# A change to a kernel

A Trainium2 kernel in raw Bass. Each change is traced through the code before it is run; then its result is given, and at the end why.

## The inputs

From the reference program:

~~~python
kernel_name = 'mk_prb_d1_jaxref_r8_3d9be5'
~~~

The reference program's inputs, by name, type and shape:

~~~text
L0_attn_x: float32 [16, 256, 128]
L0_attn_Wq: float32 [8, 8]
L0_attn_Wk: float32 [8, 8]
L0_attn_Wv: float32 [8, 8]
L0_ffn_gate_w: float32 [128, 16]
L0_ffn_gate_b: float32 [16]
L0_ffn_w1: float32 [16, 128, 176]
L0_ffn_b1: float32 [16, 176]
L0_ffn_w3: float32 [16, 128, 176]
L0_ffn_b3: float32 [16, 176]
L0_ffn_w2: float32 [16, 176, 128]
L0_ffn_b2: float32 [16, 128]
L0_ffn_sw1: float32 [128, 352]
L0_ffn_sb1: float32 [352]
L0_ffn_sw3: float32 [128, 352]
L0_ffn_sb3: float32 [352]
L0_ffn_sw2: float32 [352, 128]
L0_ffn_sb2: float32 [128]
~~~

## The kernel

This version passes the check below. Parts that the changes do not touch are left out, as marked.

~~~python
import concourse.bass as bass
from concourse import mybir
from contextlib import ExitStack
ALU = mybir.AluOpType
ACT = mybir.ActivationFunctionType
AX = mybir.AxisListType
F32 = mybir.dt.float32
F32R = mybir.dt.float32r
BF16 = mybir.dt.bfloat16
I32 = mybir.dt.int32
U32 = mybir.dt.uint32
P = 128
C, T = 16, 256
N = C * T
NT = N // P
GT = 4
NG = NT // GT
GW = GT * P
QT = 2 * GT
POOLED = (4, 5)
HT = NT // 2
H, D = 16, 8
NE, F = 16, 176
FH = F // 2
FP = 96
SP3 = 112
F2 = 2 * F
SF = 352
SCH = [(0, 128), (128, 128), (256, 96)]
NB = len(SCH)
NS = (2 * N + NE * (P - 1)) // P
UN = 20
FULL = 17
HELD = 4
EHELD = 8
NP = (NS + 1) // 2
UP_BANK = (0, 2)
X_BANK, AT_BANK, DN_BANK = (2, 5), (7, 4), 6
ROW = P + 16
TOK, CWT = P + 1, P + 2
RS = N // P + 1
ND = NS - 2 * N // P
NSL = NE * RS + ND
NZ = NE + ND
CL, NC = 2, NT // 2
YX = 8
DONE = (HT, HT + 8, HT + 12, HT + 14, NT)
LV = len(DONE) + 1
TAIL = tuple((c, 2) for c in range(0, C - 2, 2)) + ((C - 2, 1), (C - 1, 1))
LOOP_ADDS = (0, 1, 2, 3, 4)
TAIL_PE = 5
TAIL_DVE = (6, 7, 8)
ADD_AT = tuple(range(64, 84))
COVER = tuple((2 * t * P + NE * (P - 1)) // P for t in DONE)
FETCH = {67: (0,), 69: (1,), 71: (2,), 73: (3,)}
FINAL = {6: 3, 7: 4, 8: 5}
LOOPED = 60
NW = 11
KEPT = 5
WP = P - 1
EARLY = ((2, 3), (5, 6))
EG = 7
G_BANK = (4, 7)
PACE_UP = {0: 4, 1: 5, 4: 6, 14: 8, 18: 9, 20: 10, 23: 11, 25: 12, 27: 13, 42: 16, 43: 17, 48: 18, 49: 19, 54: 20, 56: 21, 58: 22, 59: 23, 62: 24}
PACE_Y = {12: 1, 17: 2, 22: 3, 28: 4, 29: 5, 34: 6, 35: 7, 37: 8}
PACE_Z = {10: 1, 16: 2, 39: 4, 46: 5, 52: 6}
EPS = 1e-5
BIG = 3.0e38
WQ = NE * F2 // NW
NBIAS = NE * F2
K_ID, K_BLK, K_U, K_ONE = 0, 128, 256, 384
K_REV = 512
K_SLOT = K_REV + NE
K_EOFF = K_SLOT + 1
K_TOK = K_EOFF + NE
K_TOK2 = K_TOK + NT
K_PAD = K_TOK2 + NT
K_RND = K_PAD + NZ
K_STEP = K_RND + LV * NE
K_GW = K_STEP + LV * NE
K_GB = K_GW + NE
K_SB = K_GB + NE
K_HL = K_SB + 2 * NB
K_FIN = K_HL + NE
K_FINB = K_FIN + UN
KW = K_FINB + UN
WARM = 9
NY = 2 * N + NZ * P
class Chain:
    def __init__(self, eng, sem):
        self.eng, self.sem, self.base, self.n = eng, sem, 0, 0
    def did(self, ins):
        ins.then_inc(self.sem, 1)
        self.n += 1
    def sync(self, ins=None):
        if ins is not None:
            self.did(ins)
        self.eng.wait_ge(self.sem, self.base + self.n)
    def turn(self, start, it, per):
        self.base, self.n = start + it * per, 0
    def after(self, total):
        self.base, self.n = 0, total
def build(nc, d):
    ctx = ExitStack()
    with ctx:
        def sb(name, shape, dt=F32):
            return ctx.enter_context(nc.sbuf_tensor(name, shape, dt))
        def sem(name):
            return ctx.enter_context(nc.semaphore(name))
        xslot = nc.dram_tensor("xslot", (NSL * P, ROW), F32).ap()
        ydram = nc.dram_tensor("ydram", (NY, P), F32).ap()
        vdram = nc.dram_tensor("vdram", (1, C * P), F32).ap()
        bdram = nc.dram_tensor("bdram", (2, NBIAS), F32).ap()
        wdram = nc.dram_tensor("wdram", (1, NBIAS), F32).ap()
        kc = sb("kc", [P, KW])
        lbf = sb("lbf", [P, P], BF16)
        obf = sb("obf", [P, P], BF16)
        X = sb("X", [P, NT, P])
        XR = sb("XR", [P, NT, ROW])
        xnT = sb("xnT", [P, N])
        prod = sb("prod", [P, 2, GW])
        st = sb("st", [P, NT, 6])
        mv = sb("mv", [P, NT, 2])
        rstd = sb("rstd", [P, NT])
        eps = sb("eps", [P, 2])
        eob = sb("eob", [2, NE], BF16)
        fzb = sb("fzb", [P, NZ * ROW])
        fz = fzb[:]
        xsum = sb("xsum", [P, C])
        wbd = sb("wbd", [P, 3, P])
        mbd = sb("mbd", [P, P])
        sw13 = sb("sw13", [P, 2 * SF])
        sw1, sw3 = sw13[:, 0:SF], sw13[:, SF:2 * SF]
        sw2 = sb("sw2", [P, NB, P])
        gw, gb = kc[:, K_GW:K_GW + NE], kc[0:1, K_GB:K_GB + NE]
        sbc = kc[:, K_SB:K_SB + 2 * NB].rearrange("p (c k) -> p c k", k=2)
        fw = sb("fw", [P, NE * (F2 + 2 * P)])
        w13 = fw[:, 0:NE * F2]
        w2 = fw[0:FP, NE * F2:NE * (F2 + 2 * P)]
        braw = sb("braw", [P, NBIAS // P])
        wneg = sb("wneg", [P, NBIAS // P])
        bhi = sb("bhi", [P, NBIAS // P], F32R)
        blo = sb("blo", [P, NBIAS // P], F32R)
        w13h = sb("w13h", [P, NE * F2], F32R)
        w13l = sb("w13l", [P, NE * F2], F32R)
        rxh = sb("rxh", [P, 4, P], F32R)
        rxl = sb("rxl", [P, 4, P], F32R)
        sc = sb("sc", [P, NT * H])
        sd = sb("sd", [P, C, 2 * H])
        pr = sc[:].rearrange("p (c r) -> p c r", c=C)
        ap = sd[:].rearrange("p (k c) r -> p k (c r)", k=2)
        alt = sb("alt", [P, NT, 2])
        mbf = sb("mbf", [P, 2, NE, HT], BF16)
        cum = sb("cum", [P, 2, NE, HT], BF16)
        gate = sb("gate", [P, 8, NT * NE])
        lg, ex, lg2, m1, m2, eq = (gate[:, k].rearrange("p (t e) -> p t e", e=NE) for k in range(6))
        keep = gate[:, 7, 0:NE * HT].rearrange("p (e t) -> p e t", t=HT)
        Vb = gate[:, 0:4].rearrange("p k w -> p (k w)").rearrange("p (c e) -> p c e", c=C)
        sm = sb("sm", [P, 8, NT])
        se = gate[:, 6, 0:3 * LV * NE].rearrange("p (k w) -> p k w", k=3)
        mxa = sb("mxa", [P, 2 * H])
        ntl = sb("ntl", [P, LV * NE], I32)
        idx = sb("idx", [P, 2, NT], I32)
        ge = gate[0:NS, 5, 0:3 * LV * NE].rearrange("p (k w) -> p k w", k=3)
        sz = sb("sz", [P, LV * NE])
        slf = sb("slf", [NS, 2])
        emi = sb("emi", [2, NS], I32)
        padr = sb("padr", [1, NE], I32)
        fin = sb("fin", [1, len(FINAL) * UN], I32)
        finf = sb("finf", [1, len(FINAL) * UN])
        sS = sb("sS", [P, 2, NB, GW])
        sG = w13l[:].bitcast(F32)[:, 0:2 * NB * GW].rearrange("p (b c w) -> p b c w", b=2, c=NB)
        vS = sb("vS", [C, P])
        def landing(c, w):
            flat, n = (XR[:].rearrange("p t r -> p (t r)"), c) if c < YX else (xnT, c - YX)
            return flat[:, n * 2 * CL * P:(n + w) * 2 * CL * P].rearrange("p (t k e) -> p t k e", k=2, e=P)
        RX = fw[:, 0:UN * ROW].rearrange("p (u r) -> p u r", r=ROW)
        prod_w = prod[:].rearrange("p b w -> p (b w)")
        sg = prod_w[:, 2 * P:2 * P + 4 * F].rearrange("p (b w) -> p b w", b=4)
        ra = sS[:, 0].rearrange("p c w -> p (c w)")[:, 0:4 * F].rearrange("p (b w) -> p b w", b=4)
        yb = fw[:, UN * ROW:UN * (ROW + P)].rearrange("p (u e) -> p u e", e=P)
        turned = sS[:, 1].rearrange("p c w -> p (c w)")[:, 0:8 * P]
        raT = turned[0:FH + 1].rearrange("p (b w) -> p b w", b=2)
        PS = ctx.enter_context(nc.psum_tensor("PS", [P, 8, 512], F32))
        MX, MX2, R1, R2, SUM, CW1, CW2 = range(7)
        ident = kc[:, K_ID:K_ID + P]
        rev_b = kc[:, K_REV:K_REV + NE].rearrange("p (a e) -> p a e", a=1).to_broadcast([P, HT, NE])
        def over_e(col):
            return col.rearrange("p (t a) -> p t a", a=1).to_broadcast([P, HT, NE])
        l_x = [sem(f"l_x{g}") for g in range(NG)]
        l_kc, l_ws, l_sw, l_s2, l_w2, l_b = (sem(n) for n in ("l_kc", "l_ws", "l_sw", "l_s2", "l_w2", "l_b"))
        cd, ca, cp = sem("cd"), sem("ca"), sem("cp")
# ... lines 193 to 197 left out
        s_cum, s_tot, s_rk, s_em, s_idx, s_cw, s_pad, s_sl, s_slt = (
            sem(n) for n in ("s_cum", "s_tot", "s_rk", "s_em", "s_idx", "s_cw", "s_pad", "s_sl", "s_slt"))
        s_up, s_sg, s_si, s_sm, s_z, s_za = (sem(n) for n in ("s_up", "s_sg", "s_si", "s_sm", "s_z", "s_za"))
        s_at, s_ax = sem("s_at"), sem("s_ax")
        k_s1, k_r1 = (sem(n) for n in ("k_s1", "k_r1"))
        d_sc = [[[sem(f"d_sc{k}{h}{q}") for q in range(2)] for h in range(2)] for k in range(2)]
        d_rx = [sem(f"d_rx{u}") for u in range(UN)]
        d_y = [sem(f"d_y{u}") for u in range(UN)]
        r_tp, r_xh, r_xl, r_up, r_sg, r_a, r_at, r_att, r_dn, r_y = (
            sem(n) for n in ("r_tp", "r_xh", "r_xl", "r_up", "r_sg", "r_a", "r_at", "r_att", "r_dn", "r_y"))
        d_yl = [sem(f"d_yl{i}") for i in range(len(TAIL))]
        d_o = sem("d_o")
# ... lines 210 to 219 left out
        def steps(run, between={}):
            for p in range(-1, NP + 2):
                if p in between:
                    between[p]()
                run(p)
        def has(p):
            return 0 <= p < NP
        def width(p):
            return min(2, NS - 2 * p)
        def ups(p, lo, hi):
            return PS[:, UP_BANK[p % 2]:UP_BANK[p % 2] + width(p), lo:hi]
        def x_bank(p):
            return PS[:, X_BANK[p > 0], 0:width(p) * P]
        block = ctx.enter_context(nc.Block(no_gpsimd_drain=True))
        @block.sync
        def _(sp):
            def load_x(g):
                sp.dma_start(X[:, g * GT:(g + 1) * GT, :].rearrange("p (c b) e -> p c (b e)", b=CL),
                             x_v[:, g * GT // CL:(g + 1) * GT // CL, :]).then_inc(l_x[g], 16)
# ... lines 239 to 244 left out
            sp.dma_start(sw13[:], d["sw13"]).then_inc(l_sw, 16)
            for g in range(4, NG):
                load_x(g)
            sp.dma_start(wbd[:].rearrange("p a b -> p (a b)"), d["wqk"]).then_inc(l_ws, 16)
# ... lines 249 to 279 left out
            def scattered(h):
                for k in range(2):
                    for q in range(2):
                        sp.wait_ge(d_sc[k][h][q], 16 * QT)
            held = [sp.alloc_register(f"slot{v}") for v in range(HELD)]
            def load(j, u, used):
                at = slice(j, j + 1) if isinstance(j, int) else bass.ds(j, 1)
                sp.reg_load(held[u % HELD], emi[1:2, at])
                if used is not None:
                    sp.wait_ge(d_y[u], 16 * used)
                sl = sp.snap(held[u % HELD], min_val=0, max_val=NSL - 1)
                sp.dma_start(RX[:, u, :], xs_v[bass.ds(sl, 1)].rearrange("s p r -> p (s r)")).then_inc(d_rx[u], 16)
# ... lines 292 to 305 left out
            def fetch(i):
                c, w = TAIL[i]
                sp.dma_start(landing(c, w), y_v[:, c * CL:(c + w) * CL, :, :]).then_inc(d_yl[i], 16)
# ... lines 309 to 323 left out
            def landed(i):
                for j in range(COVER[1], COVER[FINAL[i] - 1]):
                    sp.wait_ge(d_y[j % UN], last[i][j])
            def store_added(i):
                c, w = TAIL[i]
                sp.wait_ge(s_l2, 2 * LOOP_ADDS.index(i) + 2)
                sp.dma_start(out_v[:, c:c + w, :],
                             X[:, c * CL:(c + w) * CL, :].rearrange("p (c b) e -> p c (b e)", b=CL)).then_inc(d_o, 16)
# ... lines 332 to 348 left out
        def _(pool):
            ch = Chain(pool, cp)
            def gate():
                pool.sem_inc(p_gate, 1)
# ... lines 353 to 402 left out
            for p in range(NP):
                pool.wait_ge(r_y, p + 1)
                for j in range(2 * p, 2 * p + width(p)):
                    v = j % UN
                    gate()
                    pool.indirect_dma_start(ydram, bass.IndirectOffsetOnAxis(ap=RX[:, v, TOK:TOK + 1].bitcast(I32), axis=0),
                                            yb[:, v, :], None).then_inc(d_y[v], 16)
        @block.vector
        def _(dve):
            ch = Chain(dve, cd)
            def stats(g):
                dve.wait_ge(l_x[g], 16)
                for t in range(g * GT, (g + 1) * GT):
                    ins = dve.bn_stats(st[:, t, :], X[:, t, :])
                ch.sync(ins)
                for t in range(g * GT, (g + 1) * GT):
                    ins = dve.bn_aggr(mv[:, t, :], st[:, t, :])
                ins.then_inc(s_var, 1)
            def invert(q):
                dve.wait_ge(s_std, q + 1)
                v = rstd[:, q * QT:(q + 1) * QT]
                dve.reciprocal(v, v).then_inc(s_rs, 1)
            def norm(g):
                dve.wait_ge(s_rs, g // 2 + 1)
                for t in range(g * GT, (g + 1) * GT):
                    ins = dve.tensor_scalar(XR[:, t, 0:P], X[:, t, :], mv[:, t, 0:1], rstd[:, t:t + 1],
                                            ALU.subtract, ALU.mult)
                ins.then_inc(s_xn, 1)
            def half(h):
                return slice(h * HT, (h + 1) * HT)
            def flat(v, h):
                return v[:, half(h)].rearrange("p t e -> p (t e)")
            def first(h):
                v = half(h)
                at = PS[:, G_BANK[h], 0:HT * NE].rearrange("p (t e) -> p t e", e=NE)
                dve.wait_ge(s_gl, (h + 1) * NG // 2)
                ch.sync(dve.tensor_reduce(sm[:, MX, v], at, AX.X, ALU.max))
                dve.tensor_tensor(lg[:, v], at, over_e(sm[:, MX, v]), ALU.subtract).then_inc(s_dl, 1)
# ... lines 441 to 447 left out
            def second(h):
                v = half(h)
                dve.tensor_reduce(sm[:, MX2, v], lg2[:, v], AX.X, ALU.max).then_inc(s_m2, 1)
                dve.wait_ge(s_m2, h + 1)
                ch.sync(dve.tensor_tensor(eq[:, v], lg2[:, v], over_e(sm[:, MX2, v]), ALU.is_equal))
                ch.sync(dve.tensor_tensor(eq[:, v], eq[:, v], rev_b, ALU.mult))
            def third(h):
                v = half(h)
                ch.sync(dve.tensor_reduce(sm[:, R2, v], eq[:, v], AX.X, ALU.max))
                ch.sync(dve.tensor_tensor(m2[:, v], over_e(sm[:, R2, v]), rev_b, ALU.is_equal))
                ch.sync(dve.tensor_tensor(mbf[:, h], m1[:, v].rearrange("p t e -> p e t"),
                                          m2[:, v].rearrange("p t e -> p e t"), ALU.add))
            def weigh(h):
                v = half(h)
                dve.wait_ge(s_exg, 2 * h + 2)
                ch.sync(dve.tensor_reduce(sm[:, SUM, v], ex[:, v], AX.X, ALU.add))
                dve.reciprocal(XR[:, v, CWT:CWT + 1], sm[:, SUM, v].rearrange("p (t a) -> p t a", a=1)).then_inc(s_cw, 1)
                dve.wait_ge(s_cw, 2 * h + 1)
                dve.tensor_tensor(alt[:, v, 1:2], sm[:, CW2, v].rearrange("p (t a) -> p t a", a=1),
                                  XR[:, v, CWT:CWT + 1], ALU.mult).then_inc(s_cw, 1)
            def rank(h):
                dve.wait_ge(k_keep, 1)
                dve.tensor_tensor_scan(cum[:, h].rearrange("p e t -> p (e t)"), keep.rearrange("p e t -> p (e t)"),
                                       mbf[:, h].rearrange("p e t -> p (e t)"), 0.0, ALU.mult, ALU.add).then_inc(s_cum, 1)
            def index(k, h):
                v = half(h)
                m, r = ((m1, R1), (m2, R2))[k]
                dve.wait_ge(s_rk, h + 1)
                if k:
                    dve.wait_ge(s_idx, 2 * h + k)
                ch.sync(dve.tensor_tensor(eq[:, v], PS[:, 4, h * HT * NE:(h + 1) * HT * NE].rearrange("p (e t) -> p t e", e=NE),
                                          m[:, v], ALU.mult))
                dve.tensor_reduce(idx[:, k, v], eq[:, v], AX.X, ALU.max).then_inc(s_idx, 1)
# ... lines 481 to 532 left out
            def final_waits():
                reach = se[0:1, 1, :].rearrange("p (k e) -> p k e", e=NE)[:, LV - len(FINAL):LV, NE - 1:NE].to_broadcast([1, len(FINAL), UN])
                at = kc[0:1, K_FIN:K_FIN + UN].rearrange("p (a j) -> p a j", a=1).to_broadcast([1, len(FINAL), UN])
                base = kc[0:1, K_FINB:K_FINB + UN].rearrange("p (a j) -> p a j", a=1).to_broadcast([1, len(FINAL), UN])
                ch.sync(dve.tensor_tensor(finf[:].rearrange("p (k j) -> p k j", j=UN), reach, at, ALU.is_gt))
                dve.scalar_tensor_tensor(out=fin[:].rearrange("p (k j) -> p k j", j=UN),
                                         in0=finf[:].rearrange("p (k j) -> p k j", j=UN), scalar=16.0, in1=base,
                                         op0=ALU.mult, op1=ALU.add).then_inc(s_fin, 1)
            def slots():
                dve.wait_ge(s_slt, 1)
                dve.tensor_copy(emi[:], PS[0:2, 4, LV * NE:LV * NE + NS]).then_inc(s_em, 1)
            def gated(g, b):
                for c, (_, m) in enumerate(SCH):
                    dve.wait_ge(s_si, g * NB + c + 1)
                    for w in (slice(0, GW // 2), slice(GW // 2, GW)):
                        ins = dve.tensor_tensor(sS[0:m, b, c, w], sS[0:m, b, c, w], sG[0:m, b, c, w], ALU.mult)
                    ins.then_inc(s_sm, 1)
            def gated_up(g, c):
                m, k, b = SCH[c][1], (c + g) % 2, g % 2
                dve.wait_ge(s_sg, g * NB + c + 2 * NB + 1)
                dve.scalar_tensor_tensor(out=sS[0:m, b, c, :], in0=PS[0:m, 2 + k, :], scalar=sbc[0:m, c, 1:2],
                                         in1=sS[0:m, b, c, :], op0=ALU.add, op1=ALU.mult).then_inc(s_sm, 1)
            def add_z(g):
                dve.wait_ge(s_z, g + 1)
                v = X[:, g * GT:(g + 1) * GT, :].rearrange("p t e -> p (t e)")
                dve.tensor_tensor(v, PS[:, 5 if g < 2 else 4, :], v, ALU.add).then_inc(s_za, 1)
            def attend_product(g, k):
                c = g * 2 + k
                prv = pr[:, c, :].rearrange("p (b h) -> p b h", b=2).rearrange(
                    "p b (h a) -> p b h a", a=1).to_broadcast([P, 2, H, D])
                vbv = Vb[:, c:c + 1, :].rearrange("p a (h e) -> p a h e", h=H).to_broadcast([P, 2, H, D])
                return dve.tensor_tensor(ap[:, k, :].rearrange("p (b h e) -> p b h e", b=2, h=H), prv, vbv, ALU.mult)
            def attend_part(n):
                c = n // 2
                if n % 2 == 0:
                    if c >= 2:
                        dve.wait_ge(s_ax, c - 1)
                    attend_product(c // 2, c % 2).then_inc(s_at, 1)
                else:
                    dve.wait_ge(s_at, c + 1)
                    dve.wait_ge(s_za, c // 2 + 1)
                    v = X[:, c * CL:(c + 1) * CL, :].rearrange("p t e -> p (t e)")
                    dve.tensor_tensor(v, ap[:, c % 2, :], v, ALU.add).then_inc(s_ax, 1)
            def score(g):
                dve.wait_ge(s_y, g + 1)
                if g >= 2:
                    ch.sync()
                dve.tensor_tensor(prod[:, g % 2, :].rearrange("p (t e) -> p t e", t=GT),
                                  PS[:, 6 + g % 2, :].rearrange("p (t e) -> p t e", t=GT),
                                  XR[:, g * GT:(g + 1) * GT, 0:P], ALU.mult).then_inc(s_pr, 1)
            def tally(g):
                dve.wait_ge(s_pr, g + 1)
                ch.did(dve.tensor_reduce(sc[:, g * GT * H:(g + 1) * GT * H],
                                         prod[:, g % 2, :].rearrange("p (r d) -> p r d", d=D), AX.X, ALU.add))
            def split(q):
                dve.wait_ge(s_wh, q + 1)
                for at in (q * WQ, q * WQ + WQ // 2):
                    cols = slice(at, at + WQ // 2)
                    ins = dve.tensor_tensor(w13l[0:WP, cols], w13[0:WP, cols], w13h[0:WP, cols].bitcast(F32), ALU.subtract)
                ins.then_inc(s_wl, 1)
            def shift_scores():
                ch.sync()
                sc_v = sc[:].rearrange("p (c r) -> p c r", c=C)
                ch.sync(dve.tensor_reduce(mxa[:], sc_v.rearrange("p c r -> p r c"), AX.X, ALU.max))
                dve.tensor_tensor(sd[:], sc_v, mxa[:].rearrange("p (a r) -> p a r", a=1).to_broadcast([P, C, 2 * H]),
                                  ALU.subtract).then_inc(s_ds, 1)
            def shares():
                dve.wait_ge(s_exa, 1)
                ch.sync(dve.tensor_reduce(mxa[:], pr.rearrange("p c r -> p r c"), AX.X, ALU.add))
                ch.sync(dve.reciprocal(mxa[:], mxa[:]))
                ch.sync(dve.tensor_tensor(pr, pr,
                                          mxa[:].rearrange("p (a r) -> p a r", a=1).to_broadcast([P, C, 2 * H]), ALU.mult))
                dve.wait_ge(d_vb, 16)
            gated(0, 0)
            first(1)
            add_z(0)
            second(1)
            gated(1, 1)
            weigh(1)
            gated_up(2, 0)
            third(1)
            gated_up(2, 1)
            rank(1)
            add_z(1)
            score(0)
            index(0, 1)
            index(1, 1)
            tally(0)
            gated_up(2, 2)
            split(0)
            gated_up(3, 0)
            score(1)
            tally(1)
            gated_up(3, 1)
            split(1)
            score(2)
            slot_table()
            gated_up(3, 2)
            split(2)
            score(3)
            slots()
            final_waits()
            tally(2)
            score(4)
            tally(3)
            tally(4)
            split(3)
            add_z(2)
            gated_up(4, 0)
            gated_up(4, 1)
            score(5)
            score(6)
            tally(5)
            gated_up(4, 2)
            tally(6)
            score(7)
            tally(7)
            shift_scores()
            split(4)
            add_z(3)
            shares()
            gated_up(5, 0)
            gated_up(5, 1)
            split(5)
            add_z(4)
            gated_up(5, 2)
            split(6)
            gated_up(6, 0)
            split(7)
            gated_up(6, 1)
            gated_up(6, 2)
            split(8)
            add_z(5)
            gated_up(7, 0)
            gated_up(7, 1)
            split(9)
            gated_up(7, 2)
            split(10)
            dve.wait_ge(s_wl, NW)
            def run(p):
                if has(p + 1):
                    q, w = 2 * ((p + 1) % 2), width(p + 1)
                    dve.wait_ge(r_xh, p + 2)
                    dve.tensor_tensor(rxl[:, q:q + w, :].rearrange("p b e -> p (b e)"), x_bank(p + 1),
                                      rxh[:, q:q + w, :].rearrange("p b e -> p (b e)").bitcast(F32), ALU.subtract).then_inc(r_xl, 1)
                if has(p):
                    q, w = 2 * (p % 2), width(p)
                    dve.wait_ge(r_sg, p + 1)
                    dve.tensor_tensor(ra[:, q:q + w, :], sg[:, q:q + w, :], ups(p, F, F2), ALU.mult).then_inc(r_a, 1)
                if has(p - 2):
                    w, v = width(p - 2), 2 * (p - 2) % UN
                    dve.wait_ge(r_dn, p - 1)
                    dve.tensor_tensor(yb[:, v:v + w, :], PS[:, DN_BANK, 0:w * P].rearrange("p (b e) -> p b e", e=P),
                                      RX[:, v:v + w, CWT:CWT + 1].to_broadcast([P, w, P]), ALU.mult).then_inc(r_y, 1)
            def dense_six():
                add_z(6)
            def add_rows(n):
                i, b, k = LOOP_ADDS[n // 4], n // 2 % 2, n % 2
                c, w = TAIL[i]
                o = X[:, (c + b) * CL:(c + b + 1) * CL, :]
                rows = landing(c, w)[:, b * CL:(b + 1) * CL, k, :]
                if k:
                    dve.wait_ge(s_l1, n // 2 + 1)
                else:
                    dve.wait_ge(d_yl[i], 16)
                dve.tensor_tensor(o, rows, o, ALU.add).then_inc(s_l2 if k else s_l1, 1)
            for p in range(-1, NP + 2):
                if p == 0:
                    dense_six()
                if p == 1:
                    add_z(7)
                    dve.memset(turned[64:96], 1.0).then_inc(k_r1, 1)
                run(p)
                if 2 <= p < 2 + C:
                    attend_part(2 * p - 4)
                    attend_part(2 * p - 3)
                for n, at in enumerate(ADD_AT):
                    if at // 2 == p:
                        add_rows(n)
            for n, i in enumerate(TAIL_DVE):
                c, w = TAIL[i]
                o = X[:, c * CL:(c + w) * CL, :]
                dve.wait_ge(d_yl[i], 16)
                dve.tensor_tensor(o, landing(c, w)[:, :, 0, :], o, ALU.add).then_inc(s_f1, 1)
                dve.wait_ge(s_f1, n + 1)
                dve.tensor_tensor(o, o, landing(c, w)[:, :, 1, :], ALU.add).then_inc(s_f2, 1)
        @block.scalar
        def _(act):
            def early(n):
                g, c = n // NB, n % NB
                m = SCH[c][1]
                act.wait_ge(s_up, n + 1)
                act.activation(sS[0:m, g, c, :], PS[0:m, EARLY[n % 2][0], :], ACT.Identity, bias=sbc[0:m, c, 0:1]).then_inc(s_sg, 1)
                act.activation(sG[0:m, g, c, :], PS[0:m, EARLY[n % 2][1], :], ACT.Identity, bias=sbc[0:m, c, 1:2]).then_inc(s_sg, 1)
            def silus(g):
                for c, (_, m) in enumerate(SCH):
                    act.wait_ge(s_sg, 2 * (g * NB + c) + 2)
                    act.activation(sS[0:m, g, c, :], sS[0:m, g, c, :], ACT.Silu).then_inc(s_si, 1)
            def shifted_exp(h):
                act.wait_ge(s_dl, h + 1)
                v = slice(h * HT, (h + 1) * HT)
                act.activation(ex[:, v, :].rearrange("p t e -> p (t e)"), lg[:, v, :].rearrange("p t e -> p (t e)"), ACT.Exp).then_inc(s_exg, 1)
            def deviation(q):
                act.wait_ge(s_var, 2 * q + 2)
                act.activation(rstd[:, q * QT:(q + 1) * QT], mv[:, q * QT:(q + 1) * QT, 1], ACT.Sqrt,
                               bias=eps[:, 0:1]).then_inc(s_std, 1)
            def copies(g):
                act.wait_ge(s_tp, g + 1)
                for k in range(2):
                    act.activation(xnT[:, g * GW + k * T:g * GW + (k + 1) * T], PS[:, g % 2, k * T:(k + 1) * T],
                                   ACT.Copy, accum_out=xsum[:, 2 * g + k:2 * g + k + 1]).then_inc(s_xt, 1)
            def second_exp(h):
                act.wait_ge(s_m2, h + 1)
                act.activation(sm[:, CW2, h * HT:(h + 1) * HT], sm[:, MX2, h * HT:(h + 1) * HT], ACT.Exp).then_inc(s_exg, 1)
            def gates(g, c):
                m, b = SCH[c][1], g % 2
                k = (c + g) % 2
                act.wait_ge(s_up, g * NB + c + 1)
                act.activation(sS[0:m, b, c, :], PS[0:m, k, :], ACT.Silu, bias=sbc[0:m, c, 0:1]).then_inc(s_sg, 1)
            def high(q):
                if q == 0:
                    act.wait_ge(d_wa, 16)
                cols = slice(q * WQ, (q + 1) * WQ)
                act.activation(w13h[0:WP, cols], w13[0:WP, cols], ACT.Copy).then_inc(s_wh, 1)
            act.wait_ge(k_warm, 1)
            act.activation(eps[:, 1:2], eps[:, 0:1], ACT.Sqrt)
            deviation(0)
            act.wait_ge(l_kc, 16)
            copies(0)
            copies(1)
            deviation(1)
            early(0)
            copies(2)
            copies(3)
            deviation(2)
            early(1)
            deviation(3)
            shifted_exp(0)
            early(2)
            early(3)
            second_exp(0)
            copies(4)
            early(4)
            copies(5)
            act.wait_ge(l_b, 16)
            act.activation(bhi[:], braw[:], ACT.Copy).then_inc(k_bh, 1)
            silus(0)
            copies(6)
            copies(7)
            early(5)
            act.wait_ge(k_mbd, 1)
            act.activation(mbd[:], PS[:, 0, 0:P], ACT.Copy).then_inc(k_mbd, 1)
            act.wait_ge(s_v, 1)
            act.activation(vS[:], PS[0:C, 1, 0:P], ACT.Copy).then_inc(s_vs, 1)
            silus(1)
            shifted_exp(1)
            second_exp(1)
            act.wait_ge(s_z, 1)
            gates(2, 0)
            gates(2, 1)
            gates(2, 2)
            act.wait_ge(s_z, 2)
            gates(3, 0)
            high(0)
            gates(3, 1)
            high(1)
            gates(3, 2)
            high(2)
            high(3)
            act.wait_ge(s_z, 3)
            gates(4, 0)
            gates(4, 1)
            gates(4, 2)
            high(4)
            act.wait_ge(s_ds, 1)
            act.activation(pr.rearrange("p c r -> p (c r)"), sd[:].rearrange("p c r -> p (c r)"), ACT.Exp,
                           scale=float(P) ** -0.5).then_inc(s_exa, 1)
            act.wait_ge(s_z, 4)
            gates(5, 0)
            gates(5, 1)
            high(5)
            gates(5, 2)
            act.wait_ge(s_z, 5)
            gates(6, 0)
            high(6)
            high(7)
            gates(6, 1)
            gates(6, 2)
            high(8)
            act.wait_ge(s_z, 6)
            gates(7, 0)
            gates(7, 1)
            high(9)
            gates(7, 2)
            high(10)
            def run(p):
                if has(p + 1):
                    q, w = 2 * ((p + 1) % 2), width(p + 1)
                    act.wait_ge(r_tp, p + 2)
                    act.activation(rxh[:, q:q + w, :].rearrange("p b e -> p (b e)"), x_bank(p + 1),
                                   ACT.Copy).then_inc(r_xh, 1)
                if has(p):
                    q, w = 2 * (p % 2), width(p)
                    act.wait_ge(r_up, p + 1)
                    act.activation(sg[:, q:q + w, :], ups(p, 0, F), ACT.Silu).then_inc(r_sg, 1)
                if has(p - 1):
                    b, w = (p - 1) % 2, width(p - 1)
                    act.wait_ge(r_at, p)
                    if p == 1:
                        act.wait_ge(k_r1, 1)
                    act.activation(raT[0:FH, b, 0:2 * w * P], PS[0:FH, AT_BANK[b], 0:2 * w * P], ACT.Copy).then_inc(r_att, 1)
            steps(run)
            c, w = TAIL[TAIL_PE]
            act.wait_ge(r_f, 1)
            act.activation(X[:, c * CL:(c + w) * CL, :].rearrange("p t e -> p (t e)"), PS[:, 0, :], ACT.Copy).then_inc(r_fs, 1)
            act.wait_ge(r_fs, 1)
            act.dma_start(out_v[:, c:c + w, :],
                          X[:, c * CL:(c + w) * CL, :].rearrange("p (c b) e -> p c (b e)", b=CL)).then_inc(d_o, 16)
            c, w = TAIL[TAIL_DVE[0]]
            act.wait_ge(s_f2, 1)
            act.dma_start(out_v[:, c:c + w, :],
                          X[:, c * CL:(c + w) * CL, :].rearrange("p (c b) e -> p c (b e)", b=CL)).then_inc(d_o, 16)
        @block.tensor
        def _(pe):
            def turn(g):
                if g in POOLED:
                    pe.wait_ge(s_xp, POOLED.index(g) + 1)
                else:
                    pe.wait_ge(s_xn, g + 1 - sum(o < g for o in POOLED))
                if g >= 2:
                    pe.wait_ge(s_xt, 2 * g - 2)
                for t in range(GT):
                    ins = pe.transpose(PS[:, g % 2, t * P:(t + 1) * P], XR[:, g * GT + t, 0:P], ident)
                ins.then_inc(s_tp, 1)
            def bias(h):
                pe.matmul(PS[:, G_BANK[h], 0:HT * NE].rearrange("p (t e) -> p t e", e=NE), kc[0:1, K_ONE:K_ONE + P],
                          gb.rearrange("p (a e) -> p a e", a=1).to_broadcast([1, HT, NE]), start=True, stop=False)
            def logits(g):
                pe.wait_ge(s_xt, 2 * g + 2)
                for t in range(g * GT, (g + 1) * GT):
                    k = t % HT
                    ins = pe.matmul(PS[:, G_BANK[t // HT], k * NE:(k + 1) * NE], xnT[:, t * P:(t + 1) * P], gw, start=False, stop=(k == HT - 1))
                ins.then_inc(s_gl, 1)
            def rank(h):
                at = PS[:, 4, h * HT * NE:(h + 1) * HT * NE].rearrange("p (e t) -> p e t", e=NE)
                pe.wait_ge(k_bf, 1)
                pe.wait_ge(s_cum, h + 1)
                pe.matmul(at, lbf[:], mbf[:, h], start=True, stop=False)
                pe.matmul(at, obf[0:2, :], eob[:].rearrange("p (e a) -> p e a", a=1).to_broadcast([2, NE, HT]), start=False, stop=False)
                if h:
                    pe.matmul(at, obf[:], cum[:, 0, :, HT - 1:HT].to_broadcast([P, NE, HT]), start=False, stop=False)
                pe.matmul(at, obf[:], cum[:, h], start=False, stop=True).then_inc(s_rk, 1)
            def project(g):
                if g >= 2:
                    pe.wait_ge(s_pr, g - 1)
                for t in range(GT):
                    tile = g * GT + t
                    ins = pe.matmul(PS[:, 6 + g % 2, t * P:(t + 1) * P], xnT[:, tile * P:(tile + 1) * P], mbd[:],
                                    start=True, stop=True)
                ins.then_inc(s_y, 1)
            def up(g, c):
                f, m = SCH[c]
                k = (c + g) % 2
                if g == 2 and c < 2:
                    pe.wait_ge(s_sg, 4 * NB - 2)
                else:
                    pe.wait_ge(s_sm, g * NB + c - 1)
                xv = xnT[:, g * GW:(g + 1) * GW]
                pe.matmul(PS[0:m, k, :], sw1[:, f:f + m], xv, start=True, stop=True)
                pe.matmul(PS[0:m, 2 + k, :], sw3[:, f:f + m], xv, start=True, stop=True).then_inc(s_up, 1)
            def early(n):
                f, m = SCH[n % NB]
                if n >= 2:
                    pe.wait_ge(s_sg, 2 * n - 2)
                xv = xnT[:, (n // NB) * GW:(n // NB + 1) * GW]
                pe.matmul(PS[0:m, EARLY[n % 2][0], :], sw1[:, f:f + m], xv, start=True, stop=True)
                pe.matmul(PS[0:m, EARLY[n % 2][1], :], sw3[:, f:f + m], xv, start=True, stop=True).then_inc(s_up, 1)
            def down(g):
                b = g % 2
                pe.wait_ge(s_sm, g * NB + NB)
                if g == 2:
                    pe.wait_ge(s_em, 1)
                elif g:
                    pe.wait_ge(s_za, g)
                for t in range(GT):
                    zt = PS[:, 5 if g < 2 else 4, t * P:(t + 1) * P]
                    for c, (_, m) in enumerate(SCH):
                        k = m + (c == NB - 1)
                        ins = pe.matmul(zt, sS[0:k, b, c, t * P:(t + 1) * P], sw2[0:k, c, :], start=(c == 0), stop=(c == NB - 1))
                ins.then_inc(s_z, 1)
            pe.wait_ge(k_warm, 2)
            for _ in range(WARM):
                pe.matmul(PS[:, 3, 0:2 * P], prod[:, 0, 0:P], prod[:, 0, 0:2 * P], start=True, stop=True)
            pe.wait_ge(l_kc, 16)
            turn(0)
            bias(0)
            turn(1)
            logits(0)
            logits(1)
            pe.wait_ge(l_sw, 16)
            early(0)
            turn(2)
            turn(3)
            early(1)
            logits(2)
            logits(3)
            early(2)
            early(3)
            turn(4)
            early(4)
            bias(1)
            logits(4)
            turn(5)
            rank(0)
            early(5)
            logits(5)
            turn(6)
            turn(7)
            logits(6)
            logits(7)
            pe.wait_ge(k_wbd, 1)
            pe.wait_ge(s_xt, 2 * NG)
            pe.matmul(PS[:, 0, 0:P], wbd[:, 0, :], wbd[:, 1, :], start=True, stop=True).then_inc(k_mbd, 1)
            pe.matmul(PS[0:C, 1, 0:P], xsum[:], wbd[:, 2, :], start=True, stop=True).then_inc(s_v, 1)
            pe.wait_ge(s_sg, 4 * NB)
            pe.wait_ge(k_s1, 1)
            pe.wait_ge(l_s2, 32)
            down(0)
            pe.wait_ge(k_mbd, 2)
            up(2, 0)
            project(0)
            pe.wait_ge(s_vs, 1)
            up(2, 1)
            down(1)
            pe.wait_ge(s_dl, 2)
            project(1)
            up(2, 2)
            rank(1)
            up(3, 0)
            pe.wait_ge(s_idx, 4)
            for k in range(LV):
                at = PS[:, 4, k * NE:(k + 1) * NE]
                ins = pe.matmul(at, obf[:], cum[:, 0, :, HT - 1], start=True, stop=(k < 2))
                if k >= 2:
                    ins = pe.matmul(at, obf[:], cum[:, 1, :, DONE[k - 1] - HT - 1], start=False, stop=True)
            ins.then_inc(s_tot, 1)
            project(2)
            up(3, 1)
            up(3, 2)
            up(4, 0)
            project(3)
            pe.wait_ge(s_sl, 1)
            pe.matmul(PS[0:2, 4, LV * NE:LV * NE + NS], slf[:], ident[0:NS, 0:NS], start=True, stop=True).then_inc(s_slt, 1)
            project(4)
            up(4, 1)
            down(2)
            project(5)
            project(6)
            up(4, 2)
            project(7)
            down(3)
            up(5, 0)
            up(5, 1)
            down(4)
            up(5, 2)
            up(6, 0)
            down(5)
            up(6, 1)
            up(6, 2)
            up(7, 0)
            up(7, 1)
            up(7, 2)
            pe.wait_ge(s_sm, NG * NB - 1)
            held = [pe.alloc_register(f"expert{v}") for v in range(EHELD)]
            def read_expert(j):
                pe.reg_load(held[j % EHELD], emi[0:1, j:j + 1])
            value = {}
            def expert(j):
                value[j] = pe.snap(held[j % EHELD], min_val=0, max_val=NE - 1)
                return value[j]
            def run(p):
                if has(p + 1):
                    if has(p):
                        pe.wait_ge(r_xl, p + 1)
                    if p == 0:
                        pe.wait_ge(s_wl, NW)
                    for i in range(width(p + 1)):
                        j = 2 * (p + 1) + i
                        pe.wait_ge(d_rx[j % UN], 16 * (j // UN + 1))
                        ins = pe.transpose(x_bank(p + 1)[:, i * P:(i + 1) * P], RX[:, j % UN, 1:P + 1], ident)
                    ins.then_inc(r_tp, 1)
                if has(p):
                    q = 2 * (p % 2)
                    if p == 0:
                        pe.wait_ge(s_sm, NG * NB)
                        pe.wait_ge(d_bup, 32)
                        pe.wait_ge(l_w2, 16)
                    if not has(p + 1):
                        pe.wait_ge(r_xl, p + 1)
                    for i in range(width(p)):
                        e = expert(2 * p + i)
                        for k, (x, w) in enumerate(((rxh, w13h), (rxl, w13h), (rxh, w13l))):
                            ins = pe.matmul(PS[:, UP_BANK[p % 2] + i, 0:F2], x[:, q + i, :], w[:, bass.ds(e * F2, F2)],
                                            start=(k == 0), stop=(k == 2))
                    ins.then_inc(r_up, 1)
                    if has(p + 1):
                        for i in range(width(p + 1)):
                            read_expert(2 * (p + 1) + i)
                if has(p - 1):
                    q, b = 2 * ((p - 1) % 2), (p - 1) % 2
                    pe.wait_ge(r_a, p)
                    if p == 1:
                        pe.wait_ge(s_pr, NG)
                    if p == 2:
                        pe.wait_ge(s_za, NG)
                    for i in range(width(p - 1)):
                        for k in range(2):
                            ins = pe.transpose(PS[0:FH, AT_BANK[b], (2 * i + k) * P:(2 * i + k + 1) * P],
                                               ra[:, q + i, k * FH:(k + 1) * FH], ident)
                    ins.then_inc(r_at, 1)
                if has(p - 2):
                    b = p % 2
                    pe.wait_ge(r_att, p - 1)
                    if p > 2:
                        pe.wait_ge(r_y, p - 2)
                    for i in range(width(p - 2)):
                        e = value.pop(2 * (p - 2) + i)
                        for k in range(2):
                            n = FH + 1 - k
                            ins = pe.matmul(PS[:, DN_BANK, i * P:(i + 1) * P], raT[0:n, b, (2 * i + k) * P:(2 * i + k + 1) * P],
                                            w2[0:n, bass.ds(e * 2 * P + k * P, P)], start=(k == 0), stop=(k == 1))
                    ins.then_inc(r_dn, 1)
            for j in range(width(0)):
                read_expert(j)
            steps(run, {0: lambda: down(6), 1: lambda: down(7)})
            pe.wait_ge(r_a, NP)
            c, w = TAIL[TAIL_PE]
            pe.wait_ge(d_yl[TAIL_PE], 16)
            at = PS[:, 0, :].rearrange("p (t e) -> p t e", e=P)
            pe.matmul(at, ident, X[:, c * CL:(c + w) * CL, :], start=True, stop=False)
            pe.matmul(at, ident, landing(c, w)[:, :, 0, :], start=False, stop=False)
            pe.matmul(at, ident, landing(c, w)[:, :, 1, :], start=False, stop=True).then_inc(r_f, 1)
def constants():
    import numpy as np
    k = np.zeros((P, KW), np.float32)
    i, j = np.arange(P)[:, None], np.arange(P)[None, :]
    k[:, K_ID:K_ID + P] = i == j
    k[:, K_BLK:K_BLK + P] = i // D == j // D
    k[:, K_U:K_U + P] = -1.0 * (i >= j)
    k[:, K_ONE:K_ONE + P] = 1
    k[:, K_REV:K_REV + NE] = NE - np.arange(NE)
    k[:, K_SLOT] = np.arange(P)
    k[:, K_EOFF:K_EOFF + NE] = np.arange(NE) * (RS * P)
    kb = k.view(np.int32)
    kb[:, K_TOK:K_TOK + NT] = (i * NT + np.arange(NT)[None, :]) * 2
    kb[:, K_TOK2:K_TOK2 + NT] = kb[:, K_TOK:K_TOK + NT] + 1
    kb[:, K_PAD:K_PAD + NZ] = 2 * N + np.arange(NZ)[None, :] * P + i
    k[:, K_RND + NE:K_RND + LV * NE] = P - 1
    k[:, K_STEP:K_STEP + LV * NE] = 1
    k[0, K_HL:K_HL + NE] = np.arange(NE) * (RS // 32 * 32 * P)
    k[1, K_HL:K_HL + NE] = np.arange(NE) * (RS % 32 * P)
    k[:, K_STEP + NE - 1:K_STEP + (LV - 1) * NE:NE] = 1 - NE
    k[0, K_FIN:K_FIN + UN] = np.arange(NS - UN, NS)
    k[0, K_FINB:K_FINB + UN] = np.arange(NS - UN, NS) // UN * 16
    return k
def arrays_of(inp):
    import numpy as np
    a = {n: np.asarray(v) for n, v in inp.items()}
    f = "L0_ffn_"
    w13 = np.concatenate([a[f + "w1"], a[f + "w3"]], axis=2)
    b13 = np.concatenate([a[f + "b1"], a[f + "b3"]], axis=1)
    w2 = np.zeros((FP, NE, 2, P), np.float32)
    w2[0:FH] = a[f + "w2"].reshape(NE, 2, FH, P).transpose(2, 0, 1, 3)
    w2[FH, :, 0] = a[f + "b2"]
    kc = constants()
    kc[:, K_GW:K_GW + NE] = a[f + "gate_w"]
    kc[:, K_GB:K_GB + NE] = a[f + "gate_b"]
    for c, (at, m) in enumerate(SCH):
        for k, n in enumerate(("sb1", "sb3")):
            v = a[f + n][at:at + m]
            kc[0:len(v), K_SB + 2 * c + k] = v
    sw2 = np.zeros((256 + SP3, P), np.float32)
    sw2[0:SF] = a[f + "sw2"]
    sw2[SF] = a[f + "sb2"]
    r = {
        "x": a["L0_attn_x"].reshape(N, P),
        "kc": kc,
        "wqk": np.concatenate([np.tile(a["L0_attn_Wq"], (H, H)), np.tile(a["L0_attn_Wk"], (H, H)),
                               np.tile(a["L0_attn_Wv"].T, (H, H))], axis=1),
        "biases": b13.reshape(P, NBIAS // P),
        "sw13": np.concatenate([a[f + "sw1"], a[f + "sw3"]], axis=1), "sw2": sw2,
        "w13": np.roll(w13.transpose(1, 0, 2).reshape(P, NE * F2), -1, axis=0),
        "w2": w2.reshape(FP, NE * 2 * P),
    }
    return {n: np.ascontiguousarray(v) for n, v in r.items()}
def program(nc, arrays):
    d = {n: nc.dram_tensor(f"in_{n}", v.shape, mybir.dt.from_np(v.dtype), kind="ExternalInput").ap()
         for n, v in arrays.items()}
    d["out"] = nc.dram_tensor("out_0", (N, P), F32, kind="ExternalOutput").ap()
    build(nc, d)
def kernel(**inputs):
    import concourse.bacc as bacc
    from concourse.bass_utils import run_bass_kernel_spmd
    arrays = arrays_of(inputs)
    nc = bacc.Bacc("TRN2", target_bir_lowering=False, num_devices=1)
    program(nc, arrays)
    r = run_bass_kernel_spmd(nc, [{f"in_{n}": v for n, v in arrays.items()}], core_ids=[0])
    return r.results[0]["out_0"].reshape(C, T, P)
~~~

## The check

Each version is built for the chip and then run in the instruction-level simulator with its race detector on. The run must end, and the outputs must be finite and agree with the reference within bounds. A version can fail by a data race, a semaphore race, a deadlock, NaN or inf, wrong values, a read of memory that it has not written, or a refusal by the build. The simulator fills memory that was never written with NaN and refuses most reads of bytes that still belong to an earlier tile. The race detector takes semaphore waits and drains, with what follows from them, as order. Queue order serves between TensorE's matmuls and transposes, except in the row-tile case below; on another engine it does not order a compute instruction's write after an earlier compute instruction's read, whatever the distance. It also counts as data races, when nothing orders them, two engines on one PSUM bank and 32-partition quadrant, reads included; two matmuls from different row tiles of one tiling mode into one bank and quadrant; and two Pool instructions in which different Q7 cores both read or both write the same 16 partitions, the cores being counted from each operand's start partition. A wait on an engine's compute instruction covers its earlier compute instructions. Most reads of SBUF or PSUM bytes last written under another tensor's name are refused, padding included.

## Change 1, to the kernel above

~~~diff
--- before.py
+++ after.py
@@ -682,7 +682,7 @@
                 if has(p - 2):
                     w, v = width(p - 2), 2 * (p - 2) % UN
                     dve.wait_ge(r_dn, p - 1)
-                    dve.tensor_tensor(yb[:, v:v + w, :], PS[:, DN_BANK, 0:w * P].rearrange("p (b e) -> p b e", e=P),
+                    dve.tensor_tensor(yb[:, v:v + w, :], PS[:, DN_BANK, 2 * (p % 2) * P:(2 * (p % 2) + w) * P].rearrange("p (b e) -> p b e", e=P),
                                       RX[:, v:v + w, CWT:CWT + 1].to_broadcast([P, w, P]), ALU.mult).then_inc(r_y, 1)
             def dense_six():
                 add_z(6)
@@ -1053,13 +1053,13 @@
                 if has(p - 2):
                     b = p % 2
                     pe.wait_ge(r_att, p - 1)
-                    if p > 2:
-                        pe.wait_ge(r_y, p - 2)
+                    if p > 3:
+                        pe.wait_ge(r_y, p - 3)
                     for i in range(width(p - 2)):
                         e = value.pop(2 * (p - 2) + i)
                         for k in range(2):
                             n = FH + 1 - k
-                            ins = pe.matmul(PS[:, DN_BANK, i * P:(i + 1) * P], raT[0:n, b, (2 * i + k) * P:(2 * i + k + 1) * P],
+                            ins = pe.matmul(PS[:, DN_BANK, (2 * b + i) * P:(2 * b + i + 1) * P], raT[0:n, b, (2 * i + k) * P:(2 * i + k + 1) * P],
                                             w2[0:n, bass.ds(e * 2 * P + k * P, P)], start=(k == 0), stop=(k == 1))
                     ins.then_inc(r_dn, 1)
             for j in range(width(0)):
~~~

### Trace

1. Hunk 1, the vector `run(p)`: the read of `PS[:, DN_BANK, ...]` moves from columns 0..w*P to columns 2*(p%2)*P..(2*(p%2)+w)*P of bank 6. Hunk 2, the tensor `run(p)`: the wait on `r_y` goes from `p > 2: r_y >= p-2` to `p > 3: r_y >= p-3`, and the matmul output moves to columns (2*b+i)*P with b = p%2. Bank 6, semaphores `r_y` and `r_dn` are touched.

2. Shapes. NS = (8192 + 16*127)//128 = 10224//128 = 79 (79*128 = 10112). NP = 40. width(p) is 2 for p < 39 and 1 for 39. For b = 1, i = 1 the output is columns 384..512, the end of the 512-column bank. For b = 1, w = 2 the read covers 256..512; for w = 1 at p = 41, b = 1 and it covers 256..384, where the writer with i = 0 writes 256..384. Both sides use p%2 of the same p, so the columns match. The PSUM operand is fp32 and stays inside one bank.

3. Order before the change. At p the PE writes pair p-2 and waits for `r_y >= p-2`. The increments of `r_y` come one per pair: pair 0 at p = 2 gives 1. At p = 3 the wait is r_y >= 1, so pair 0 has been read. Before the change the previous pair's read is always complete before the next pair's write.

4. Order after the change. At p = 3 no `r_y` wait exists. At p = 4 the wait is r_y >= 1, so pair 0 has been read, which covers reuse of columns 0..256. Pair 1's read of columns 256..512 may still be running. By bytes this is sound, as pair 2 writes the same half as pair 0.

5. Question: does the DVE read of pair p-3 overlap the PE write of pair p-2 in bank 6? Both halves are in bank 6, on all 128 partitions, hence the same four quadrants. The Trainium skill's PSUM page says that two engines on one bank and quadrant collide even at disjoint columns, and the check counts it as a data race. Some other wait may still order them.

6. The PE's waits before the down matmul at p = 3: `r_xl >= 4` (has(4) and has(3)), `d_rx`, `r_a >= 3`, `s_za` only at p = 2, and `r_att >= 2`. The DVE's order within run(p): rxl(p+1), r_a(p), then y(p-2). The read of pair 0 occurs in DVE run(2), followed in run(3) by rxl for pair 4 with `.then_inc(r_xl, 1)`, whose count becomes 5, and ra(3), count 4.

7. At PE p = 3, `pe.wait_ge(r_xl, p + 1)` is r_xl >= 4. rxl for pair 0 is made in run(-1), count 1; pair 3 in run(2), count 4. In DVE run(2) that precedes y(0). `r_a >= 3` is ra(2), run(2), also ahead of y(0). `r_att >= 2` is raT for pair 1, made by ScalarE at its p = 2, which waits for `r_at >= 2`; the PE raises that in its p = 2 after `r_a >= 2`. None reaches past y(0) on DVE.

8. Question: does ScalarE carry it? The PE's `r_tp` for pair 4 at p = 3 waits on r_xl >= 4 and `d_rx`. ACT makes rxh(4) after it, which the PE does not await at p = 3. `d_rx[j % UN]` for j = 8, 9 is a first load, since j < 20, and needs no `d_y`. So no chain closes it for p = 3.

9. A middle trip, p = 20: the writer of pair 18 needs r_y >= 17; the read of pair 17 is y in DVE run(19), count 18. r_xl >= 21 is rxl(20) in run(19), before y(17). r_a >= 20 is ra(19) in run(19), before it too. `d_rx` for pair 21 (j = 42) needs a load that waits for `d_y` of j = 22, pair 11, long before. The read of pair 17 is unordered against the write of pair 18 in bank 6. The last trip, p = 41: r_y >= 38 against read 38 (pair 38 has count 39), the same gap.

10. Data accuracy: start=True at each k = 0 clears the `has_written` bits of the bank, but each group of two matmuls closes before the next opens, and clearing leaves data alone. The other half's finished values survive. Values would be right.

11. Semaphores: `r_y` is raised only by DVE and dropped waits are weaker, so no deadlock arises. `pool.wait_ge(r_y, p + 1)` is untouched. The `yb` side and `raT` reuse: `r_att` for raT buffer b waits for `r_at`, raised by the PE after its earlier down matmuls in queue order. That remains.

12. Forecast: from p = 3 on, the down matmul of one pair and the DVE read of the previous pair share bank 6 in every quadrant with no wait between them. The race detector should report this as a data race before any wrong value could appear.

Verdict before the run: it fails with a data race (chance of passing: 4 in 100).

### Result

The version failed with a data race.

~~~text
PsumBankConflict: PSUM bank conflict (core 0): PE WRITE(PS) and the earlier DVE READ(PS) both use PSUM bank 6, partitions 0-31, and nothing orders them: the earlier instruction is DVE instruction #245 and engine PE is only synchronized with DVE instructions through #244.
Prior Instruction I-2323 : DVE TensorTensor wait:S[r_dn]>=1 out=[dt.float32@fw_set+2880:[[9728, 128], [1, 256]]] in=[dt.float32@PS_set+3072:[[4096, 128], [1, 256]], dt.float32@fw_set+130:[[9728, 128], [144, 2], [0, 128]]] op=AluOpType.mult  update:S[r_y]++1
Current Instruction I-3625 :  PE Matmult out=[dt.float32@PS_set+3328:[[4096, 128], [1, 128]]] in=[dt.float32@fw_set:R[PE_tmp_3623][[9728, 89], [1, 128]], dt.float32@sS_set+2048:[[3072, 89], [1, 128]]] start_tensor_calc=True stop_tensor_calc=False tile_size=(128, 128) tile_position=(0, 0) 
~~~

## Trying a fix

Steps 5 to 8 found this. DVE #245, waiting `r_dn`>=1, is pair 0's read; PE is covered through #244, while its matmul at offset 3328 writes pair 1, same bank 6. The halves need different banks; bank 4 is idle at odd p once `r_att` is met.

~~~diff
--- before.py
+++ after.py
@@ -683,5 +683,5 @@
                     w, v = width(p - 2), 2 * (p - 2) % UN
                     dve.wait_ge(r_dn, p - 1)
-                    dve.tensor_tensor(yb[:, v:v + w, :], PS[:, DN_BANK, 2 * (p % 2) * P:(2 * (p % 2) + w) * P].rearrange("p (b e) -> p b e", e=P),
+                    dve.tensor_tensor(yb[:, v:v + w, :], PS[:, (DN_BANK, AT_BANK[1])[p % 2], 2 * (p % 2) * P:(2 * (p % 2) + w) * P].rearrange("p (b e) -> p b e", e=P),
                                       RX[:, v:v + w, CWT:CWT + 1].to_broadcast([P, w, P]), ALU.mult).then_inc(r_y, 1)
             def dense_six():
@@ -1042,4 +1042,6 @@
                     q, b = 2 * ((p - 1) % 2), (p - 1) % 2
                     pe.wait_ge(r_a, p)
+                    if p > 3 and p % 2 == 0:
+                        pe.wait_ge(r_y, p - 2)
                     if p == 1:
                         pe.wait_ge(s_pr, NG)
@@ -1060,5 +1062,5 @@
                         for k in range(2):
                             n = FH + 1 - k
-                            ins = pe.matmul(PS[:, DN_BANK, (2 * b + i) * P:(2 * b + i + 1) * P], raT[0:n, b, (2 * i + k) * P:(2 * i + k + 1) * P],
+                            ins = pe.matmul(PS[:, (DN_BANK, AT_BANK[1])[b], (2 * b + i) * P:(2 * b + i + 1) * P], raT[0:n, b, (2 * i + k) * P:(2 * i + k + 1) * P],
                                             w2[0:n, bass.ds(e * 2 * P + k * P, P)], start=(k == 0), stop=(k == 1))
                     ins.then_inc(r_dn, 1)
~~~

Consecutive pairs now use banks 6 and 4, so an odd step needs no wait for the previous read. The new risk is bank 4's transposes at even p: `r_y` >= p-2 puts them after the read of pair p-3, and covers bank 6's older read too. That read needs only `r_dn` from PE step p-1, so no cycle forms. `r_att` orders ScalarE's reads before the odd matmuls. A pass is likely. Chance of passing: 90 in 100.

The patched version passed the check.

The run confirms the repair in the simulator only, as the patched version was not run on a chip. It cures the fault: the halves get separate banks, odd steps keep the overlap, and even steps give it up, waiting ahead of bank 4's transposes, earlier than the old wait. The kept `p - 3` wait is now redundant. "needs only `r_dn`": DVE first waits `r_xh` and `r_sg` there, also traceable to PE steps through p-1.

## Why change 1 failed

The rule, from the Trainium skill's PSUM page and the stated check, is bank × quadrant, not bytes: columns in separate halves of one bank do not keep two engines apart. Before the change, `r_y` >= p - 2 ahead of the down matmul ordered the previous pair's read before it.

A chip would be harmed where the accesses overlap: the same page says a TensorE write against a VectorE read raises `PSUM_COLLISION`, and colliding reads mostly return wrong data.

The trace in hindsight. The forecast was right, by the right cause. Steps 5 to 7 decided it, and they hold: one bank, the same quadrants, and no count that PE awaits at p = 3 reaching past the read of pair 0.

Step 10, "Values would be right", is false for a chip: it weighs only `has_written` bits and leaves out that a read colliding with a TensorE write mostly gets wrong data.

The result settles p = 3. The later trips of step 9 were not reached in the failing run. What steps 8 and 9 say of `d_y` likely holds, but rests on left-out lines: the calls of `load` in the sync block, which set its `used` argument, are not printed. The patched version adds no use of those calls.

To carry over. When a PSUM buffer is doubled inside one bank and the wait on its reader is loosened by a turn, check whether any remaining wait orders the other engine's read before the write in that bank and quadrant; disjoint columns do not help.
